# A change to a kernel

A Trainium2 kernel in raw Bass. Each change is traced through the code before it is run; then its result is given, and at the end why.

## The inputs

From the reference program:

~~~python
kernel_name = 'mk_xattn_ffn_d2_seqx_r8_496b78'
~~~

The reference program's inputs, by name, type and shape:

~~~text
x: float32 [64, 64, 256]
ctx_2048: float32 [64, 64, 256]
mask_BxS2_ik0: int32 [64, 64]
L0_xattn_W_q: float32 [64, 512]
L0_xattn_W_kv: float32 [64, 1024]
L0_xattn_W_out: float32 [512, 64]
L0_xattn_b_out: float32 [64]
L0_ffn_gate_w: float32 [16, 256]
L0_ffn_w1: float32 [16, 64, 256]
L0_ffn_w2: float32 [16, 256, 64]
L0_ffn_w3: float32 [16, 64, 256]
L0_ffn_ws_gate: float32 [256, 256]
L0_ffn_ws_up: float32 [256, 256]
L0_ffn_ws_down: float32 [256, 256]
L0_ffn_shared_gate_w: float32 [1, 256]
L1_xattn_Wq: float32 [256, 256]
L1_xattn_bq: float32 [256]
L1_xattn_Wk: float32 [256, 256]
L1_xattn_bk: float32 [256]
L1_xattn_Wv: float32 [256, 256]
L1_xattn_bv: float32 [256]
L1_xattn_Wo: float32 [256, 256]
L1_xattn_bo: float32 [256]
L1_xattn_ln_gamma: float32 [256]
L1_xattn_ln_beta: float32 [256]
L1_xattn_residual_scale: float32 []
L1_ffn_gate_w: float32 [32, 256]
L1_ffn_gate_b: float32 [32]
L1_ffn_w_gate: float32 [32, 256, 128]
L1_ffn_b_gate: float32 [32, 128]
L1_ffn_w_up: float32 [32, 256, 128]
L1_ffn_b_up: float32 [32, 128]
L1_ffn_w_down: float32 [32, 128, 256]
L1_ffn_b_down: float32 [32, 256]
~~~

## The kernel

This version passes the check below. Parts that the changes do not touch are left out, as marked.

~~~python
import concourse.bass as bass
from concourse import mybir
from contextlib import ExitStack
F32 = mybir.dt.float32
BF16 = mybir.dt.bfloat16
I32 = mybir.dt.int32
ALU = mybir.AluOpType
ACT = mybir.ActivationFunctionType
AX = mybir.AxisListType
P = 128
B, S, H = 64, 64, 256
T = B * S
NT = T // P
KT = H // P
EPS = 1e-5
A_HEADS = 8
A_DH = 64
A_N = H
LEAD = 2
class Phase:
    def __init__(self, ctx, nc, name):
        self.ctx, self.nc, self.name = ctx, nc, name
# ... lines 23 to 28 left out
    def sbuf(self, name, shape, dt=F32):
        return self.ctx.enter_context(self.nc.sbuf_tensor(f"{self.name}_{name}", shape, dt))
    def psum(self, name, shape, dt=F32):
        return self.ctx.enter_context(self.nc.psum_tensor(f"{self.name}_{name}", shape, dt))
    def sem(self, name):
        semaphore = self.nc.alloc_semaphore(f"{self.name}_{name}")
        self.semaphores.append(semaphore)
        return semaphore
def setup_attention_weights(nc, ins, sb):
    with ExitStack() as ctx:
        ph = Phase(ctx, nc, "fold")
# ... lines 40 to 43 left out
        ps = ph.psum("ps_fold", [P, 2, A_HEADS * S])
# ... lines 45 to 47 left out
        copied = ph.sem("copied")
        block = ctx.enter_context(nc.Block())
        @block.sync
        def _(sp):
            for c in range(2):
                sp.dma_start(wq[:, :, c, :], ins["wq"]).then_inc(weights_in, 16)
                sp.dma_start(wv[:, :, c, :], ins["wv"]).then_inc(weights_in, 16)
                sp.dma_start(sb["b_out"][c * S:(c + 1) * S, :], ins["b_out"]).then_inc(weights_in, 16)
            sp.dma_start(wk[:, :, :], ins["wk"]).then_inc(weights_in, 16)
            sp.dma_start(wo[:, :, :], ins["wo"]).then_inc(weights_in, 16)
        @block.gpsimd
        def _(pool):
            pool.memset(sb["minus_half"][:, :], -0.5)
            pool.memset(sb["onesf"][:, :], 1.0)
            pool.memset(sb["ident"][:, :], 0.0).then_inc(zeroed, 1)
            pool.wait_ge(zeroed, 1)
            pool.affine_select(out=sb["ident"][:, :], in_=sb["ident"][:, :], compare_op=ALU.not_equal, fill=1.0,
                               base=0, pattern=[[-1, P]], channel_multiplier=1).then_inc(zeroed, 1)
        @block.tensor
        def _(pe):
            pe.wait_ge(weights_in, 16 * 8)
            for h in range(A_HEADS):
                nc.tensor.matmul(ps[:, 0, h * S:(h + 1) * S], wq[:, h, :, :].rearrange("d c s -> d (c s)"),
                                 wk[:, h, :], start=True, stop=True)
            for h in range(A_HEADS):
                last = nc.tensor.matmul(ps[:, 1, h * S:(h + 1) * S], wv[:, h, :, :].rearrange("d c s -> d (c s)"),
                                        wo[:, h, :], start=True, stop=True)
# ... lines 75 to 95 stand in the diff
        xn = ph.sbuf("xn", [P, 2, A_N])
        stats = ph.sbuf("stats", [P, 6])
        mv = ph.sbuf("mean_var", [P, 2])
        vare = ph.sbuf("var_eps", [P, 1])
        rstd = ph.sbuf("rstd", [P, 1])
        q_sb = ph.sbuf("q_sb", [P, 2, A_N])
        prob = ph.sbuf("prob", [P, 2, 4, A_N])
        negmax = ph.sbuf("negmax", [P, 2, 4])
# ... lines 104 to 115 stand in the diff
        q_made, q_ready = ph.sem("q_made"), ph.sem("q_ready")
# ... lines 117 to 145 stand in the diff
            load(0, 1)
            for into, source in later:
# ... lines 148 to 246 stand in the diff
                step_done(act, rsum_ready, it, r - 2)
                for c in range(4):
                    last = nc.scalar.activation(prob[:, r % 2, c, :], ps_s[:, r % 2, c, :], ACT.Exp,
# ... lines 250 to 281 stand in the diff
                nc.vector.bn_aggr(mv[:, :], stats[:, :]).then_inc(ln_steps, 1)
                dve.wait_ge(ln_steps, base + 2)
# ... lines 284 to 292 stand in the diff
                step_done(dve, s_made, it, r)
                step_done(dve, exp_ready, it, r - 2)
                nc.vector.tensor_reduce(negmax[:, r % 2, :], ps_s[:, r % 2, :, :], AX.X, ALU.max,
                                        negate=True).then_inc(max_ready, 1)
            def reciprocals(it, r):
                step_done(dve, exp_ready, it, r)
                step_done(dve, prob_ready, it, r - 2)
# ... lines 300 to 342 stand in the diff
                step_done(pool, rsum_ready, it, r)
                nc.gpsimd.tensor_tensor(prob[:, r % 2, :, :], prob[:, r % 2, :, :],
                                        rsum[:, r % 2, :].unsqueeze(2).to_broadcast([P, 4, A_N]),
# ... lines 346 to 358 stand in the diff
                    step(it, r)
            for r in range(BODY):
                step(NT // 2 - 1, r)
GT = 4
NG = NT // GT
GN = GT * P
# ... lines 365 to 389 left out
def setup_constants(nc, ins, sb, moes):
    m0, m1 = moes
    TERMS = 3
    with ExitStack() as ctx:
        ph = Phase(ctx, nc, "const")
# ... lines 395 to 439 left out
        def _(sp):
            sp.dma_start(rest[:, 0, :], ins["bias_gu1"]).then_inc(bias_in, 16)
            sp.wait_ge(split, 2 * TERMS - 1)
            sp.wait_ge(zeroed, 2)
            sp.dma_start(sb["b_down"][0:m1.E, :], ins["b_down1"]).then_inc(spread, 16)
# ... lines 445 to 447 left out
def block_tables(nc, sb, m, later=(), later_loaded=None):
    E, NB = m.E, m.NB
    with ExitStack() as ctx:
        ph = Phase(ctx, nc, f"{m.name}_tables")
# ... lines 452 to 459 left out
        ps = ph.psum("ps_tables", [P, 4, 512])
# ... lines 461 to 467 left out
        def _(pe):
            nc.tensor.matmul(ps[0:E, 0, 0:1], m.total[:, :], sb["ones"][:, 0:1], start=True, stop=True)
            nc.tensor.matmul(ps[0:1, 1, 0:E], sb["ones"][:, 0:1], m.total[:, :], start=True, stop=True).then_inc(pe_done, 1)
            pe.wait_ge(dve_done, 5)
            nc.tensor.matmul(ps[0:E, 2, 0:1], sb["upto"][0:E, 0:E], blocks[:, :], start=True, stop=True)
            nc.tensor.matmul(ps[:, 2, 128:128 + E], blocks_wide[:, :], sb["before"][0:E, 0:E], start=True, stop=True)\
# ... lines 474 to 476 left out
            nc.tensor.matmul(ps[0:1, 3, 256:256 + NB], blocks[:, :], below[:, :], start=True, stop=True).then_inc(pe_done, 1)
        def pad(eng, first):
            eng.wait_ge(tables_ready, 1)
            with eng.Fori(0, E // 2) as e:
                at = eng.value_load(m.pad_row[0:1, bass.ds(e * 2 + first, 1)], min_val=0, max_val=(E - 1) * m.CAP + T)
                eng.dma_start(m.rows_in[bass.ds(at, P), :], sb["zeros"][:, :]).then_inc(padded[first], 16)
# ... lines 483 to 487 left out
        def _(dve):
            dve.wait_ge(pe_done, 1)
            nc.vector.tensor_scalar(count[:, 0:1], ps[0:E, 0, 0:1], float(P - 1), None, ALU.add).then_inc(dve_done, 1)
            nc.vector.tensor_tensor(m.pad_row[:, :], ps[0:1, 1, 0:E], m.region[0:1, 0, :], ALU.add).then_inc(tables_ready, 1)
# ... lines 492 to 499 left out
            nc.vector.tensor_copy(count[:, 1:2], ps[0:E, 2, 0:1]).then_inc(tables_ready, 1)
# ... lines 501 to 505 left out
            nc.vector.tensor_reduce(esum[:, :], wexp[:, :, :], AX.X, ALU.add).then_inc(dve_done, 1)
# ... lines 507 to 512 left out
            nc.vector.tensor_scalar(m.block_expert[:, :], ps[0:1, 3, 0:NB], float(E - 1), None, ALU.min).then_inc(dve_done, 1)
            nc.vector.tensor_scalar(row[:, 0, :], ps[0:1, 3, 0:NB], float(m.CAP), None, ALU.mult).then_inc(dve_done, 1)
            nc.vector.tensor_tensor(row[:, 1, :], sb["block_iota"][0:1, 0:NB], ps[0:1, 3, 256:256 + NB], ALU.subtract).then_inc(dve_done, 1)
            dve.wait_ge(dve_done, 12)
            nc.vector.scalar_tensor_tensor(out=m.block_row[:, :], in0=row[:, 1, :], scalar=float(P), in1=row[:, 0, :],
                                           op0=ALU.mult, op1=ALU.add).then_inc(dve_done, 1)
# ... lines 519 to 526 left out
def experts(nc, sb, m, w_gu, w_down, bias, up_ones, activate):
    NB, I = m.NB, m.I
    BODY = 4
    NI = NB // (2 * BODY)
    with ExitStack() as ctx:
        ph = Phase(ctx, nc, f"{m.name}_experts")
# ... lines 533 to 540 left out
        ps_y = ph.psum("ps_y", [P, 2, 2, H])
# ... lines 542 to 544 left out
        x_made, x_ready = ph.sem("x_made"), ph.sem("x_ready")
# ... lines 546 to 548 left out
        y_made, y_ready = ph.sem("y_made"), ph.sem("y_ready")
# ... lines 550 to 553 left out
        def done(eng, s, it, r):
            eng.wait_ge(s, it * BODY + (r + 1 + LD))
        def exists(it, r):
            return not isinstance(it, int) or 0 <= it * BODY + r < NB // 2
        def run(eng, step):
            for r in range(-2, BODY + 1):
                step(0, r)
            with eng.Fori(1, NI - 1) as it:
                for r in range(1, BODY + 1):
                    step(it, r)
            for r in range(1, BODY + 1):
                step(NI - 1, r)
        @block.sync
        def _(sp):
            top = m.E * m.CAP + (m.spare - 1) * P
            def load(it, r):
# ... lines 570 to 575 left out
                for b in range(2):
                    sp.dma_start(rows[:, r % BODY, b, :], m.rows_in[bass.ds(at[b], P), :]).then_inc(rows_loaded[r % BODY], 16)
# ... lines 578 to 583 left out
        def _(pe):
            pe.wait_ge(opened, 1)
            loaded = {}
# ... lines 587 to 592 left out
            def step(it, r):
# ... lines 594 to 623 left out
                        last = nc.tensor.transpose(ps_a[0:I, b * P:(b + 1) * P], work[:, r % 2, 3, b, :], sb["ident"][:, :])
                    last.then_inc(at_made, 1)
                if exists(it, r - 1):
# ... lines 627 to 634 left out
                    last.then_inc(y_made, 1)
            run(pe, step)
        @block.scalar
        def _(act):
            act.wait_ge(opened, 1)
            def step(it, r):
                if exists(it, r + 2):
# ... lines 642 to 644 left out
                    nc.scalar.activation(rows_t[:, q % 2, :, :, :], ps_x[:, q % 2, :, :, :], ACT.Copy).then_inc(x_ready, 1)
                if exists(it, r + 1):
                    activate.function(nc, act, done, it, r + 1, ps_gu, work, act_sems)
                if exists(it, r):
                    done(act, at_made, it, r)
                    done(act, y_made, it, r - 2)
                    nc.scalar.activation(act_t[0:I, r % 2, :, :], ps_a[0:I, 0:2 * P].rearrange("p (b t) -> p b t", b=2),
                                         ACT.Copy).then_inc(at_ready, 1)
            run(act, step)
        @block.vector
        def _(dve):
            dve.wait_ge(opened, 1)
            def step(it, r):
                def copy_out():
                    if exists(it, r - 1):
                        q = r - 1
                        done(dve, y_made, it, q)
                        if not (isinstance(it, int) and it * BODY + q < 2):
                            dve.wait_ge(rows_stored[q % 2], it * (8 * BODY) + 16 * (q // 2))
                        nc.vector.tensor_copy(outs[:, q % 2, :, :], ps_y[:, q % 2, :, :]).then_inc(y_ready, 1)
                if exists(it, r + 1):
                    activate.product(nc, dve, done, it, r + 1, ps_gu, work, act_sems, BODY, copy_out)
                else:
                    copy_out()
# ... lines 669 to 728 left out
class Routing:
    def __init__(self, ctx, nc, sb, m, wg, bias):
        ph = Phase(ctx, nc, f"{m.name}_routing")
        E, K = m.E, m.K
        self.nc, self.sb, self.m, self.wg, self.bias = nc, sb, m, wg, bias
# ... lines 734 to 744 left out
        self.ps = ph.psum("ps_logits", [P, 512])
# ... lines 746 to 755 left out
    STEPS = 9
    def step_done(self, dve, it, q, n):
        dve.wait_ge(self.steps, it * (2 * self.STEPS) + (self.STEPS * q + n))
# ... lines 759 to 765 left out
    def choose(self, dve, it, q, done):
        nc, m, K, E = self.nc, self.m, self.m.K, self.m.E
        done(dve, self.logits_made, it, q)
        ps = self.ps[:, 0:GT * self.W].rearrange("p (j e) -> p j e", j=GT)
# ... lines 770 to 802 left out
        nc, sb, m, E = self.nc, self.sb, self.m, self.m.E
# ... lines 804 to 806 left out
            nc.tensor.matmul(out, sb["before"][:, :], self.mask[:, j, :], start=True, stop=False)
# ... lines 808 to 851 left out
def shared_expert(nc, sb, m, w):
    with ExitStack() as ctx:
        ph = Phase(ctx, nc, "shared")
        x_sb = sb["x"]
# ... lines 856 to 859 left out
        xn = ph.sbuf("xn", [P, 2, GT, H])
# ... lines 861 to 866 left out
        ps_o = ph.psum("ps_o", [P, 2, H])
# ... lines 868 to 871 left out
        rstd_ready, xn_ready = ph.sem("rstd_ready"), ph.sem("xn_ready")
# ... lines 873 to 877 left out
        o_made = [ph.sem("o_made0"), ph.sem("o_made1")]
        x_ready = [ph.sem("x_ready0"), ph.sem("x_ready1")]
# ... lines 880 to 882 left out
        def exists(it, q):
            return not isinstance(it, int) or it * 2 + q < NG
# ... lines 885 to 887 left out
            def transposes(it, q):
                done(pe, xn_ready, it, q)
                done(pe, xt_ready, it, q - 1)
                for j in range(GT):
                    for kt in range(KT):
                        last = nc.tensor.transpose(ps_x[:, kt, j * P:(j + 1) * P], xn[:, q % 2, j, kt * P:(kt + 1) * P],
                                                   sb["ident"][:, :])
                last.then_inc(xt_made, 1)
# ... lines 896 to 916 left out
            def step(it, q):
                done(pe, xt_ready, it, q)
                rt.make_logits(pe, it, q, xt[:, q % 2, :, :], done)
                gate_up_half(it, q, 0)
                gate_up_half(it, q, 1)
                rt.make_ranks(pe, it, q, done)
                if exists(it, q + 1):
                    transposes(it, q + 1)
                down(it, q, 0)
                down(it, q, 1)
# ... lines 927 to 941 left out
            def step(it, q):
                done(act, rt.logits_ready, it, q)
                done(act, x_ready[1], it, q - 1)
                nc.scalar.activation(sg[:, :], rt.logits[:, :, m.E], ACT.Sigmoid).then_inc(sg_ready, 1)
                for f in range(2):
                    done(act, gu_made[f], it, q)
                    done(act, h_ready[f], it, q - 1)
                    nc.scalar.activation(silu[:, f, :], ps_gu[:, f, 0, :], ACT.Silu).then_inc(silu_ready[f], 1)
                if exists(it, q + 1):
                    copy_xt(it, q + 1)
# ... lines 952 to 1003 left out
            def step(it, q):
                if exists(it, q + 1):
                    norm_deviation(nc, pool, sb, it, q + 1, vare, rstd, norm_steps, xn_ready, rstd_ready, done)
                if exists(it, q) and not (isinstance(it, int) and it * 2 + q == 0):
                    rt.mark_sent(pool, it, q - 1)
                rt.scatter(pool, it, q, xn[:, q % 2, :, :], range(GT), done)
# ... lines 1010 to 1018 left out
def norm_statistics(nc, dve, x_sb, it, q, stats, mv, vare, norm_steps, passed):
    base = it * 6 + 3 * q
    for j in range(GT):
        last = nc.vector.bn_stats(stats[:, j, :], x_sb[:, bass.ds((it * 2 + q) * GT + j, 1), :].rearrange("p a n -> p (a n)"))
    last.then_inc(norm_steps, 1)
    dve.wait_ge(norm_steps, base + 1)
    dve.sem_inc(passed, 1)
    for j in range(GT):
        last = nc.vector.bn_aggr(mv[:, j, :], stats[:, j, :])
    last.then_inc(norm_steps, 1)
    dve.wait_ge(norm_steps, base + 2)
    nc.vector.tensor_scalar(vare[:, :], mv[:, :, 1], EPS, None, ALU.add).then_inc(norm_steps, 1)
# ... lines 1031 to 1035 left out
def norm_apply(nc, dve, x_sb, it, q, mv, rstd, xn, rstd_ready, xn_ready, done, free):
    done(dve, rstd_ready, it, q)
    free()
    for j in range(GT):
        last = nc.vector.tensor_scalar(xn[:, j, :],
                                       x_sb[:, bass.ds((it * 2 + q) * GT + j, 1), :].rearrange("p a n -> p (a n)"),
                                       mv[:, j, 0:1], rstd[:, j:j + 1], ALU.subtract, ALU.mult)
    last.then_inc(xn_ready, 1)
# ... lines 1044 to 1068 left out
def combine0(nc, sb, m):
    K = m.K
    with ExitStack() as ctx:
        ph = Phase(ctx, nc, "combine0")
# ... lines 1073 to 1095 left out
        def _(dve):
# ... lines 1097 to 1103 left out
            def tile(it, q, j):
# ... lines 1105 to 1110 left out
                for k in range(K):
                    into = x if k == K - 1 else acc[:, j, k % 2, :]
                    add = x if k == 0 else acc[:, j, (k - 1) % 2, :]
# ... lines 1114 to 1132 left out
C_HALF = C_HEADS // KT
VW = C_DH + 1
def attention1(nc, ins, sb, m, w):
    with ExitStack() as ctx:
        ph = Phase(ctx, nc, "attn1")
        x_sb, ident = sb["x"], sb["ident"]
# ... lines 1139 to 1163 left out
        ps_s = ph.psum("ps_s", [P, KT, 512])
# ... lines 1165 to 1169 left out
        loaded = [ph.sem("ct_loaded0"), ph.sem("ct_loaded1")]
# ... lines 1171 to 1185 left out
        BODY = 2 * GT
# ... lines 1187 to 1203 left out
        def run(eng, step):
            for r in range(BODY):
                step(0, r)
            with eng.Fori(1, NG // 2 - 1) as it:
                for r in range(BODY):
                    step(it, r)
            for r in range(BODY + 2 * GT + 2):
                step(NG // 2 - 1, r)
# ... lines 1212 to 1230 left out
        def _(pe):
# ... lines 1232 to 1234 left out
            def values(it, r, u):
                ct_loaded(it, r // GT)
                use_done(pe, bank_free, it, u - 1)
                for kt in range(KT):
                    last = nc.tensor.matmul(ps_q[:, 0:H], ct[:, (r // GT) % 2, kt, (r % GT) * P:(r % GT + 1) * P],
                                            w["v"][:, kt, :], start=(kt == 0), stop=(kt == KT - 1))
                last.then_inc(bank_made, 1)
            def project(it, q, f, u, weights, source):
                use_done(pe, bank_free, it, u - 1)
                for kt in range(KT):
                    last = nc.tensor.matmul(ps_q[:, :], weights[:, kt, f * P:(f + 1) * P], source[:, kt, :],
                                            start=(kt == 0), stop=(kt == KT - 1))
                last.then_inc(bank_made, 1)
# ... lines 1248 to 1265 left out
            def transposes(it, q, source, ready, free, made):
                gdone(pe, ready, it, q)
                for s, d in free:
                    gdone(pe, s, it, q + d)
                for j in range(GT):
                    for kt in range(KT):
                        last = nc.tensor.transpose(ps_x[:, kt, j * P:(j + 1) * P], source[:, j, kt * P:(kt + 1) * P], ident[:, :])
                last.then_inc(made, 1)
# ... lines 1274 to 1280 left out
            def outputs(it, r):
                tdone(pe, exp_ready, it, r)
                use_done(pe, bank_free, it, value_use(r - 2))
                tdone(pe, heads_ready, it, r - 1)
                for h in range(C_HALF):
                    for f in range(KT):
                        hh = f * C_HALF + h
                        last = nc.tensor.matmul(ps_pv[f * S:(f + 1) * S, h * 2 * VW:(h + 1) * 2 * VW],
                                                probs[:, r % 2, f, h * S:(h + 1) * S],
                                                v_bd[:, r % 4, hh, :, :].rearrange("p b d -> p (b d)"), start=True, stop=True)
                last.then_inc(pv_made, 1)
# ... lines 1292 to 1335 left out
        def _(act):
# ... lines 1337 to 1350 left out
            def copy_transposed(it, q, out, made, ready, reader):
                gdone(act, made, it, q)
                reader(it, q)
                last = nc.scalar.activation(out[:, :, :], ps_x[:, :, :], ACT.Copy)
                last.then_inc(ready, 1)
# ... lines 1356 to 1389 left out
        def _(dve):
# ... lines 1391 to 1401 left out
            def copy_values(it, r, u):
                use_done(dve, bank_made, it, u)
                tdone(dve, pv_made, it, r - 4)
                for b in range(2):
                    half = slice(b * S, (b + 1) * S)
                    last = nc.vector.tensor_tensor(v_bd[half, r % 4, :, b, 0:C_DH],
                                                   ps_q[half, 0:H].rearrange("p (h d) -> p h d", h=C_HEADS),
                                                   w["bv"][half, :].rearrange("p (h d) -> p h d", h=C_HEADS), ALU.add)
                last.then_inc(bank_free, 1)
# ... lines 1411 to 1420 left out
            def normalise(it, r):
                tdone(dve, pv_made, it, r)
                ps = ps_pv[:, 0:C_HALF * 2 * VW].rearrange("p (h b v) -> p h b v", h=C_HALF, b=2)
# ... lines 1424 to 1430 left out
            def delta_statistics(it, r):
# ... lines 1432 to 1442 left out
                nc.vector.tensor_scalar(vare_d[:, r % 2:r % 2 + 1], mv_d[:, r % 2, 1:2], w["rs"][:, 1:2], EPS,
                                        ALU.mult, ALU.add).then_inc(steps_d, 1)
            def residual(it, r):
                tile = x_sb[:, bass.ds(it * BODY + r, 1), :].rearrange("p a n -> p (a n)")
                tdone(dve, rstd_d_ready, it, r)
                tdone(dve, xb_ready, it, r)
                tdone(dve, x_ready, it, r - 1)
                nc.vector.scalar_tensor_tensor(out=scaled[:, :], in0=delta[:, r % 2, :], scalar=mv_d[:, r % 2, 0:1],
                                               in1=w["gamma"][:, :], op0=ALU.subtract, op1=ALU.mult).then_inc(scaled_ready, 1)
                tdone(dve, scaled_ready, it, r)
                nc.vector.scalar_tensor_tensor(out=tile, in0=scaled[:, :], scalar=rstd_d[:, r % 2:r % 2 + 1],
                                               in1=xb[:, r % 2, :], op0=ALU.mult, op1=ALU.add).then_inc(x_ready, 1)
# ... lines 1455 to 1496 left out
        def _(pool):
# ... lines 1498 to 1511 left out
            def add_beta(it, r):
                tdone(pool, scaled_ready, it, r - 2)
                tdone(pool, x_ready, it, r - 2)
                nc.gpsimd.tensor_tensor(xb[:, r % 2, :], x_sb[:, bass.ds(it * BODY + r, 1), :].rearrange("p a n -> p (a n)"),
                                        w["beta"][:, :], ALU.add).then_inc(xb_ready, 1)
# ... lines 1517 to 1547 left out
def setup_attention1(nc, ins, sb, w):
    with ExitStack() as ctx:
        ph = Phase(ctx, nc, "setup1")
        mask_i = ph.sbuf("mask_i", [P, NT], I32)
        rs = ph.sbuf("rs_in", [P, 1])
        loaded, steps, masked = ph.sem("weights_loaded"), ph.sem("scale_steps"), ph.sem("mask_steps")
# ... lines 1554 to 1556 left out
        def _(sp):
            for n in names:
                sp.dma_start(w[n][:, :, :], ins["w_" + n]).then_inc(loaded, 16)
            for n in ("bq", "bk"):
                sp.dma_start(w[n][:, :], ins[n]).then_inc(loaded, 16)
            for n in ("bv", "bo", "beta", "gamma", "gate_b"):
                sp.dma_start(w[n][:, :], ins[n].broadcast_to([P, w[n].shape[1]])).then_inc(loaded, 16)
            sp.dma_start(rs[:, :], ins["rs"].broadcast_to([P, 1])).then_inc(loaded, 16)
            sp.dma_start(mask_i[:, :], ins["mask"]).then_inc(loaded, 16)
        @block.vector
        def _(dve):
            dve.wait_ge(loaded, 16 * 14)
# ... lines 1569 to 1593 left out
def combine1(nc, sb, m, out):
    K, E = m.K, m.E
    with ExitStack() as ctx:
        ph = Phase(ctx, nc, "combine1")
# ... lines 1598 to 1604 left out
        ps_t = ph.psum("ps_t", [P, GT, P])
# ... lines 1606 to 1635 left out
                        last = nc.tensor.transpose(ps_t[0:E, j, :], by_expert[:, j, :], sb["ident"][:, :])
# ... lines 1637 to 1644 left out
        def _(act):
            act.wait_ge(opened, 1)
            with act.Fori(0, NG // 2) as it:
                for q in range(2):
                    act.wait_ge(we_t_made, it * 2 + (q + 1))
                    nc.scalar.activation(by_expert_t[0:E, q, :, :], ps_t[0:E, :, :], ACT.Copy).then_inc(we_t_ready, 1)
        @block.vector
        def _(dve):
# ... lines 1653 to 1656 left out
            def stage(it, q):
# ... lines 1658 to 1669 left out
                nc.vector.tensor_reduce(by_expert[:, :, :], weighted[:, :, :].rearrange("p (j k) e -> p j e k", j=GT),
                                        AX.X, ALU.add).then_inc(weight_steps, 1)
            def tile(it, q, j):
# ... lines 1673 to 1679 left out
                nc.vector.tensor_tensor(acc[:, j, 1, :], x, ps_b[:, j, 0:H], ALU.add).then_inc(steps, 1)
# ... lines 1681 to 1699 left out
            dve.wait_ge(used, NT + GT)
        @block.sync
        def _(sp):
# ... lines 1703 to 1707 left out
            sp.wait_ge(stored, 16 * NT)
def build_program(nc, ins, out):
    with ExitStack() as ctx:
# ... lines 1711 to 1714 left out
        sb = dict(x=sbt("x_sb", [P, NT, H]), ident=sbt("ident", [P, P]), minus_half=sbt("minus_half", [P, 1]),
# ... lines 1716 to 1719 left out
                  b_out=sbt("b_out", [P, 1]))
# ... lines 1721 to 1728 left out
        with ExitStack() as layer0:
# ... lines 1730 to 1734 left out
            w_gu0 = sb0("w_gu0", [P, m0.E, KT, 2 * m0.I])
            w_down0 = sb0("w_down0", [P, m0.E, H])
            sb["w_down0"] = w_down0
            later = [(w0["gate"][:, :, :], ins["w0_gate"]), (w0["shared_in"][:, :, :, :], ins["shared_in"]),
                     (w0["shared_out"][:, :, :], ins["shared_out"]), (w_gu0[:, :, :, :], ins["w_gu0"]),
                     (w_down0[0:m0.I, :, :], ins["w_down0"]), (w_down1[:, :, :], ins["w_down1"])]
# ... lines 1741 to 1748 stand in the diff
                later += [(m.rows_in[m.E * m.CAP:m.E * m.CAP + m.spare * P, :].rearrange("(c p) h -> p c h", p=P),
                           sb["zeros"][:, :].unsqueeze(1).to_broadcast([P, m.spare, H])) for m in (m0, m1)]
                attention0(nc, ins, sb, later, later_loaded)
            wait_for(nc, later_loaded, 16 * len(later))
            shared_expert(nc, sb, m0, w0)
            block_tables(nc, sb, m0)
            experts(nc, sb, m0, w_gu0, w_down0, None, None, Swish)
            combine0(nc, sb, m0)
        attention1(nc, ins, sb, m1, w1)
        with nc.sbuf_tensor("w_gu1", [P, m1.E, KT, 2 * m1.I], F32) as w_gu1:
            half = m1.E // 2
            block_tables(nc, sb, m1, [(w_gu1[:, c:c + half, :, :], ins["w_gu1"][:, c:c + half, :, :]) for c in (0, half)],
# ... lines 1761 to 1769 left out
def _heads(w):
    return w.reshape(64, 8, 64).transpose(2, 1, 0)
def _rows(w):
    return w.T.reshape(KT, P, -1).transpose(1, 0, 2)
def _layouts(a):
    import numpy as np
    w_k, w_v = np.split(a["L0_xattn_W_kv"], 2, axis=1)
    e0, e1 = a["L0_ffn_w1"].shape[0], a["L1_ffn_w_gate"].shape[0]
    gu0 = np.concatenate([a["L0_ffn_w1"], a["L0_ffn_w3"]], axis=1).transpose(0, 2, 1)
# ... lines 1779 to 1784 stand in the diff
        "shared_in": np.stack([_rows(a["L0_ffn_ws_gate"]), _rows(a["L0_ffn_ws_up"])], axis=1),
        "shared_out": _rows(a["L0_ffn_ws_down"]),
        "w_gu0": gu0.reshape(e0, KT, P, -1).transpose(2, 0, 1, 3),
        "w_down0": a["L0_ffn_w2"].transpose(2, 0, 1),
        "ctx_t": a["ctx_2048"].reshape(T, H).T.reshape(KT, P, T).transpose(1, 0, 2),
        "mask": a["mask_BxS2_ik0"].reshape(NT, P).T,
        "w_q": _rows(a["L1_xattn_Wq"]), "w_k": _rows(a["L1_xattn_Wk"]), "w_v": _rows(a["L1_xattn_Wv"]),
        "w_o": _rows(a["L1_xattn_Wo"]), "w_gate": _rows(a["L1_ffn_gate_w"]),
        "bq": a["L1_xattn_bq"].reshape(KT, P).T, "bk": a["L1_xattn_bk"].reshape(KT, P).T,
        "bv": a["L1_xattn_bv"].reshape(1, H), "bo": a["L1_xattn_bo"].reshape(1, H),
        "beta": a["L1_xattn_ln_beta"].reshape(1, H), "gamma": a["L1_xattn_ln_gamma"].reshape(1, H),
        "gate_b": a["L1_ffn_gate_b"].reshape(1, -1), "rs": a["L1_xattn_residual_scale"].reshape(1, 1),
        "w_gu1": gu1.reshape(e1, KT, P, -1).transpose(2, 0, 1, 3),
# ... lines 1798 to 1800 left out
def kernel(**inputs):
# ... lines 1802 to 1805 left out
    arrays, ins = {}, {}
    for name, a in _layouts({n: np.asarray(a) for n, a in inputs.items()}).items():
        arrays["in_" + name] = np.ascontiguousarray(a)
        ins[name] = nc.dram_tensor("in_" + name, a.shape, mybir.dt.from_np(a.dtype), kind="ExternalInput").ap()
# ... lines 1810 to 1813 left out
~~~

## The check

Each version is built for the chip and then run in the instruction-level simulator with its race detector on. The run must end, and the outputs must be finite and agree with the reference within bounds. A version can fail by a data race, a semaphore race, a deadlock, NaN or inf, wrong values, a read of memory that it has not written, or a refusal by the build. The simulator fills memory that was never written with NaN and refuses most reads of bytes that still belong to an earlier tile.

## Change 1, to the kernel above

~~~diff
--- before.py
+++ after.py
@@ -75,21 +75,22 @@
             last.then_inc(folded, 1)
         @block.vector
         def _(dve):
-            nc.vector.memset(sb["a_bd"][:, :, :], 0.0).then_inc(copied, 1)
-            nc.vector.memset(sb["ctx_bd"][:, :, :], 0.0).then_inc(copied, 1)
+            nc.vector.memset(sb["a_bd"][:, :, :, :], 0.0).then_inc(copied, 1)
+            nc.vector.memset(sb["ctx_bd"][:, :, :, :], 0.0).then_inc(copied, 1)
             dve.wait_ge(folded, 1)
             dve.wait_ge(copied, 2)
             for c in range(2):
                 half = slice(c * S, (c + 1) * S)
-                nc.vector.tensor_scalar(sb["a_bd"][half, :, half], ps[half, 0, :].rearrange("p (h s) -> p h s", h=A_HEADS),
+                nc.vector.tensor_scalar(sb["a_bd"][half, c, :, :].rearrange("p g n -> p (g n)"), ps[half, 0, :],
                                         float(A_DH) ** -0.5, None, ALU.mult).then_inc(copied, 1)
-            nc.vector.tensor_copy(sb["bv"][:, :], ps[:, 1, :]).then_inc(copied, 1)
-            dve.wait_ge(copied, 5)
+                nc.vector.tensor_copy(sb["bv"][half, :, :],
+                                      ps[half, 1, :].rearrange("p (g c s) -> p g c s", c=2, s=S)[:, :, c, :]).then_inc(copied, 1)
+            dve.wait_ge(copied, 6)
             dve.wait_ge(weights_in, 16 * 8)
 def attention0(nc, ins, sb, later=(), later_written=None):
-    HD = A_HEADS
-    STEPS = NT * HD
-    BODY = 2 * HD
+    STEPS = 8
+    TOTAL = NT * STEPS
+    BODY = 2 * STEPS
     with ExitStack() as ctx:
         ph = Phase(ctx, nc, "attn0")
         x_sb, a_bd, bv, ctx_bd, ident = sb["x"], sb["a_bd"], sb["bv"], sb["ctx_bd"], sb["ident"]
@@ -104,12 +105,13 @@
         sums = ph.sbuf("sums", [P, 2, 4])
         rsum = ph.sbuf("rsum", [P, 2, 4])
         prob_t = ph.sbuf("prob_t", [P, 2, 2, 2, A_N])
-        v_sb = ph.sbuf("v_sb", [P, 2, 2, 2, A_HEADS * S])
+        ctx_keys = ph.sbuf("ctx_keys", [P, 2, 2, 2, S])
+        y_sb = ph.sbuf("y_sb", [P, 4, A_N])
         ps_s = ph.psum("ps_s", [P, 2, 4, A_N])
         ps_t = ph.psum("ps_t", [P, 2, 2, A_N])
-        ps_qv = ph.psum("ps_qv", [P, 2, A_N])
-        ps_o = ph.psum("ps_o", [P, 512])
-        loaded = [ph.sem("pair_loaded0"), ph.sem("pair_loaded1")]
+        ps_qo = ph.psum("ps_qo", [P, 2, A_N])
+        ps_y = ph.psum("ps_y", [P, 512])
+        loaded = [ph.sem("tile_loaded0"), ph.sem("tile_loaded1")]
         ln_steps = ph.sem("ln_steps")
         rstd_ready = ph.sem("rstd_ready")
         xn_ready = ph.sem("xn_ready")
@@ -117,29 +119,41 @@
         s_made, max_ready, exp_ready = ph.sem("s_made"), ph.sem("max_ready"), ph.sem("exp_ready")
         rsum_ready, prob_ready = ph.sem("rsum_ready"), ph.sem("prob_ready")
         t_made, t_ready = ph.sem("t_made"), ph.sem("t_ready")
-        o_made = ph.sem("o_made")
-        v_made, v_ready = ph.sem("v_made"), ph.sem("v_ready")
-        x_ready = ph.sem("x_ready")
+        y_made, y_ready = ph.sem("y_made"), ph.sem("y_ready")
+        o_made, x_ready = ph.sem("o_made"), ph.sem("x_ready")
         opened = ph.sem("opened")
         passed = ph.sem("passed")
         block = ctx.enter_context(nc.Block())
         def step_done(eng, s, it, r):
             eng.wait_ge(s, it * BODY + (r + 1 + LEAD))
-        def pair_done(eng, s, it, q):
+        def two_done(eng, s, it, p):
+            eng.wait_ge(s, it * (BODY // 2) + (p + 1 + LEAD))
+        def tile_done(eng, s, it, q):
             eng.wait_ge(s, it * 2 + (q + 1 + LEAD))
-        def pair_loaded(eng, it, q):
-            eng.wait_ge(loaded[q % 2], it * 48 + 48 * (q // 2 + 1))
+        def tile_loaded(eng, it, q):
+            eng.wait_ge(loaded[q % 2], it * 64 + 64 * (q // 2 + 1))
         def exists(it, r):
-            return not isinstance(it, int) or it * BODY + r < STEPS
+            return not isinstance(it, int) or 0 <= it * BODY + r < TOTAL
+        def run(eng, step):
+            for r in range(2):
+                step(0, r)
+            with eng.Fori(0, NT // 2 - 1) as it:
+                for r in range(2, BODY + 2):
+                    step(it, r)
+            for r in range(2, BODY + 2):
+                step(NT // 2 - 1, r)
         @block.sync
         def _(sp):
             sp.wait_ge(opened, 1)
             def load(it, q):
                 tile = it * 2 + q
                 for c in range(2):
-                    sp.dma_start(ctx_bd[c * S:(c + 1) * S, q % 2, c * A_N:(c + 1) * A_N],
-                                 ins["ctx"][bass.ds(tile * 2 + c, 1), :, :].rearrange("b s n -> (b s) n"))\
+                    sp.dma_start(ctx_bd[c * S:(c + 1) * S, q % 2, :, c * A_N:(c + 1) * A_N],
+                                 ins["ctx"][bass.ds(tile * 2, 2), :, :].rearrange("b s n -> s b n"))\
                       .then_inc(loaded[q % 2], 16)
+                sp.dma_start(ctx_keys[:, q % 2, :, :, :],
+                             ins["ctx_keys"][bass.ds(tile, 1), :, :, :, :].rearrange("a p b k s -> (a p) b k s"))\
+                  .then_inc(loaded[q % 2], 16)
                 sp.dma_start(x_sb[:, bass.ds(tile, 1), :].rearrange("p a n -> p (a n)"),
                              ins["x"][bass.ds(tile * P, P), :]).then_inc(loaded[q % 2], 16)
             load(0, 0)
@@ -148,99 +162,85 @@
                 sp.dma_start(into, source).then_inc(later_written, 16)
             with sp.Fori(0, NT // 2 - 1) as it:
                 for q in range(2):
-                    step_done(sp, s_made, it, q * HD + HD - 1)
+                    step_done(sp, s_made, it, q * STEPS + STEPS - 1)
                     sp.sem_inc(passed, 1)
-                    step_done(sp, v_made, it, q * HD + HD - 1)
+                    step_done(sp, y_made, it, q * STEPS + STEPS - 1)
                     sp.sem_inc(passed, 1)
-                    pair_done(sp, xn_ready, it, q)
+                    tile_done(sp, xn_ready, it, q)
                     sp.sem_inc(passed, 1)
                     load(it, q + 2)
         @block.tensor
         def _(pe):
             pe.wait_ge(opened, 1)
             def queries(it, r):
-                pair_done(pe, xn_ready, it, r // HD)
+                tile_done(pe, xn_ready, it, r // STEPS)
                 step_done(pe, q_ready, it, r - 1)
-                if exists(it, r + 3):
-                    step_done(pe, v_ready, it, max(r + 3, HD - 2) if isinstance(it, int) and it == 0 else r + 3)
-                nc.tensor.matmul(ps_qv[:, 0, :], a_bd[:, r % HD, :], xn[:, (r // HD) % 2, :],
+                if exists(it, r - 7):
+                    two_done(pe, x_ready, it, (r - 7) // 2)
+                nc.tensor.matmul(ps_qo[:, 0, :], a_bd[:, r % 2, r % STEPS // 2, :], xn[:, (r // STEPS) % 2, :],
                                  start=True, stop=True).then_inc(q_made, 1)
             def scores(it, r):
-                pair_loaded(pe, it, r // HD)
+                tile_loaded(pe, it, r // STEPS)
                 step_done(pe, q_ready, it, r)
                 step_done(pe, exp_ready, it, r - 2)
                 for qt in range(2):
-                    last = nc.tensor.matmul(ps_s[:, r % 2, 2 * qt:2 * qt + 2, :].rearrange("p b k -> p (b k)"),
-                                            q_sb[:, r % 2, qt * P:(qt + 1) * P], ctx_bd[:, (r // HD) % 2, :],
+                    last = nc.tensor.matmul(ps_s[:, r % 2, 2 * qt:2 * qt + 2, :].rearrange("p h k -> p (h k)"),
+                                            q_sb[:, r % 2, qt * P:(qt + 1) * P], ctx_bd[:, (r // STEPS) % 2, r % 2, :],
                                             start=True, stop=True)
                 last.then_inc(s_made, 1)
+            def project(it, r):
+                step_done(pe, y_ready, it, r)
+                step_done(pe, q_ready, it, r + 5) if exists(it, r + 5) else None
+                for b in range(2):
+                    last = nc.tensor.matmul(ps_qo[b * S:(b + 1) * S, 1, :], bv[:, r % STEPS // 2, :],
+                                            y_sb[:, (r - 1 + b) % 4, :], start=True, stop=True)
+                last.then_inc(o_made, 1)
             def transposes(it, r):
                 step_done(pe, prob_ready, it, r)
                 step_done(pe, t_ready, it, r - 1)
-                for b in range(2):
+                for h in range(2):
                     for kt in range(2):
                         for qt in range(2):
-                            last = nc.tensor.transpose(ps_t[:, b, kt, qt * P:(qt + 1) * P],
-                                                       prob[:, r % 2, 2 * qt + b, kt * P:(kt + 1) * P], ident[:, :])
+                            last = nc.tensor.transpose(ps_t[:, h, kt, qt * P:(qt + 1) * P],
+                                                       prob[:, r % 2, 2 * qt + h, kt * P:(kt + 1) * P], ident[:, :])
                 last.then_inc(t_made, 1)
-            def outputs(it, r):
-                h, pair = r % HD, r // HD
+            def context_sums(it, r):
                 step_done(pe, t_ready, it, r)
-                if h == 0:
-                    step_done(pe, v_ready, it, pair * HD + HD - 1)
-                    pair_done(pe, x_ready, it, pair - 1)
+                step_done(pe, y_ready, it, r - 1)
                 for kt in range(2):
-                    for b in range(2):
-                        last = nc.tensor.matmul(ps_o[b * S:(b + 1) * S, 0:A_N],
-                                                v_sb[:, pair % 2, b, kt, h * S:(h + 1) * S], prob_t[:, r % 2, b, kt, :],
-                                                start=(h == 0 and kt == 0), stop=(h == HD - 1 and kt == 1))
-                last.then_inc(o_made, 1)
-            def values(it, r):
-                pair_loaded(pe, it, r // HD)
-                step_done(pe, v_ready, it, r - 1)
-                if not (isinstance(it, int) and it * BODY + r < HD - 1):
-                    step_done(pe, q_ready, it, r - 5)
-                b, kt, ch = (r % HD) // 4, (r % HD) // 2 % 2, r % 2
-                nc.tensor.matmul(ps_qv[:, 1, :], ctx_bd[:, (r // HD) % 2, b * A_N + kt * P:b * A_N + (kt + 1) * P],
-                                 bv[:, ch * A_N:(ch + 1) * A_N], start=True, stop=True).then_inc(v_made, 1)
+                    for h in range(2):
+                        last = nc.tensor.matmul(ps_y[h * S:(h + 1) * S, 0:A_N], ctx_keys[:, (r // STEPS) % 2, r % 2, kt, :],
+                                                prob_t[:, r % 2, h, kt, :], start=(kt == 0), stop=(kt == 1))
+                last.then_inc(y_made, 1)
             def step(it, r):
-                if exists(it, r + 7):
-                    values(it, r + 7)
                 if exists(it, r + 3):
                     queries(it, r + 3)
                 if exists(it, r + 2):
                     scores(it, r + 2)
-                transposes(it, r)
-                if r > 0 or not isinstance(it, int) or it > 0:
-                    outputs(it, r - 1)
-            for r in range(HD - 1):
-                values(0, r)
+                if r % 2 == 1 and exists(it, r - 2):
+                    project(it, r - 2)
+                if exists(it, r):
+                    transposes(it, r)
+                if exists(it, r - 1):
+                    context_sums(it, r - 1)
             queries(0, 0)
             queries(0, 1)
             scores(0, 0)
             queries(0, 2)
             scores(0, 1)
-            step(0, 0)
-            with pe.Fori(0, NT // 2 - 1) as it:
-                for r in range(1, BODY + 1):
-                    step(it, r)
-            for r in range(1, BODY):
-                step(NT // 2 - 1, r)
-            outputs(NT // 2 - 1, BODY - 1)
+            run(pe, step)
         @block.scalar
         def _(act):
             act.wait_ge(opened, 1)
-            def copy_values(it, r):
-                b, kt, ch = (r % HD) // 4, (r % HD) // 2 % 2, r % 2
-                step_done(act, v_made, it, r)
-                if r % HD == 0:
-                    step_done(act, o_made, it, (r // HD - 2) * HD + HD - 1) if not (isinstance(it, int) and it * BODY + r < BODY) else None
-                nc.scalar.activation(v_sb[:, (r // HD) % 2, b, kt, ch * A_N:(ch + 1) * A_N], ps_qv[:, 1, :],
-                                     ACT.Copy).then_inc(v_ready, 1)
             def copy_queries(it, r):
                 step_done(act, q_made, it, r)
                 step_done(act, s_made, it, r - 2)
-                nc.scalar.activation(q_sb[:, r % 2, :], ps_qv[:, 0, :], ACT.Copy).then_inc(q_ready, 1)
+                nc.scalar.activation(q_sb[:, r % 2, :], ps_qo[:, 0, :], ACT.Copy).then_inc(q_ready, 1)
+            def copy_sums(it, r):
+                step_done(act, y_made, it, r)
+                if exists(it, r - 4):
+                    two_done(act, o_made, it, (r - 4) // 2)
+                nc.scalar.activation(y_sb[:, r % 4, :], ps_y[:, 0:A_N], ACT.Copy).then_inc(y_ready, 1)
             def exps(it, r):
                 step_done(act, max_ready, it, r)
                 step_done(act, t_made, it, r - 2)
@@ -250,32 +250,25 @@
                                                 bias=negmax[:, r % 2, c:c + 1], accum_out=sums[:, r % 2, c:c + 1])
                 last.then_inc(exp_ready, 1)
             def step(it, r):
+                if exists(it, r - 2):
+                    copy_sums(it, r - 2)
                 if exists(it, r + 3):
                     copy_queries(it, r + 3)
-                if exists(it, r + 7):
-                    copy_values(it, r + 7)
                 if exists(it, r + 2):
                     exps(it, r + 2)
-            for r in range(HD - 1):
-                copy_values(0, r)
             copy_queries(0, 0)
             copy_queries(0, 1)
             exps(0, 0)
             copy_queries(0, 2)
             exps(0, 1)
-            step(0, 0)
-            with act.Fori(0, NT // 2 - 1) as it:
-                for r in range(1, BODY + 1):
-                    step(it, r)
-            for r in range(1, BODY):
-                step(NT // 2 - 1, r)
+            run(act, step)
         @block.vector
         def _(dve):
             dve.wait_ge(opened, 1)
             def norm_statistics(it, q):
                 tile = x_sb[:, bass.ds(it * 2 + q, 1), :].rearrange("p a n -> p (a n)")
                 base = it * 6 + 3 * q
-                pair_loaded(dve, it, q)
+                tile_loaded(dve, it, q)
                 nc.vector.bn_stats(stats[:, :], tile).then_inc(ln_steps, 1)
                 dve.wait_ge(ln_steps, base + 1)
                 dve.sem_inc(passed, 1)
@@ -284,9 +277,9 @@
                 nc.vector.tensor_scalar(vare[:, :], mv[:, 1:2], EPS, None, ALU.add).then_inc(ln_steps, 1)
             def norm_apply(it, q):
                 tile = x_sb[:, bass.ds(it * 2 + q, 1), :].rearrange("p a n -> p (a n)")
-                pair_done(dve, rstd_ready, it, q)
+                tile_done(dve, rstd_ready, it, q)
                 if not (isinstance(it, int) and it * 2 + q < 2):
-                    step_done(dve, q_made, it, (q - 2) * HD + HD - 1)
+                    step_done(dve, q_made, it, (q - 2) * STEPS + STEPS - 1)
                 nc.vector.tensor_scalar(xn[:, q % 2, :], tile, mv[:, 0:1], rstd[:, 0:1],
                                         ALU.subtract, ALU.mult).then_inc(xn_ready, 1)
             def maxima(it, r):
@@ -300,43 +293,41 @@
                 nc.vector.reciprocal(rsum[:, r % 2, :], sums[:, r % 2, :]).then_inc(rsum_ready, 1)
             def copy_transposed(it, r):
                 step_done(dve, t_made, it, r)
-                step_done(dve, o_made, it, r - 2)
+                step_done(dve, y_made, it, r - 2)
                 nc.vector.tensor_copy(prob_t[:, r % 2, :, :, :], ps_t[:, :, :, :]).then_inc(t_ready, 1)
-            def residual(it, q):
-                tile = x_sb[:, bass.ds(it * 2 + q, 1), :].rearrange("p a n -> p (a n)")
-                step_done(dve, o_made, it, q * HD + HD - 1)
-                nc.vector.scalar_tensor_tensor(out=tile, in0=ps_o[:, 0:A_N], scalar=sb["b_out"][:, 0:1], in1=tile,
-                                               op0=ALU.add, op1=ALU.add).then_inc(x_ready, 1)
+            def residual(it, p):
+                tile = x_sb[:, bass.ds(it * 2 + p // 4, 1), :].rearrange("p a n -> p (a n)")
+                two_done(dve, o_made, it, p)
+                two_done(dve, x_ready, it, p - 1)
+                if p % 4 == 3:
+                    nc.vector.scalar_tensor_tensor(out=tile, in0=ps_qo[:, 1, :], scalar=sb["b_out"][:, 0:1], in1=tile,
+                                                   op0=ALU.add, op1=ALU.add).then_inc(x_ready, 1)
+                else:
+                    nc.vector.tensor_tensor(tile, ps_qo[:, 1, :], tile, ALU.add).then_inc(x_ready, 1)
             def step(it, r):
-                if r % HD == 1 and not (isinstance(it, int) and it == 0 and r == 1):
-                    residual(it, r // HD - 1)
                 if exists(it, r + 2):
                     maxima(it, r + 2)
                 if exists(it, r + 1):
                     reciprocals(it, r + 1)
-                copy_transposed(it, r)
-                if r % HD == 1 and exists(it, r + HD):
-                    norm_statistics(it, r // HD + 1)
-                if r % HD == 3 and exists(it, r + HD):
-                    norm_apply(it, r // HD + 1)
+                if r % 2 == 1 and exists(it, r - 2):
+                    residual(it, (r - 3) // 2)
+                if exists(it, r):
+                    copy_transposed(it, r)
+                if r % STEPS == 1 and exists(it, r + STEPS):
+                    norm_statistics(it, r // STEPS + 1)
+                if r % STEPS == 3 and exists(it, r + STEPS):
+                    norm_apply(it, r // STEPS + 1)
             norm_statistics(0, 0)
             norm_apply(0, 0)
             maxima(0, 0)
             maxima(0, 1)
             reciprocals(0, 0)
-            step(0, 0)
-            step(0, 1)
-            with dve.Fori(0, NT // 2 - 1) as it:
-                for r in range(2, BODY + 2):
-                    step(it, r)
-            for r in range(2, BODY):
-                step(NT // 2 - 1, r)
-            residual(NT // 2 - 1, 1)
-            pair_done(dve, x_ready, NT // 2 - 1, 1)
+            run(dve, step)
+            two_done(dve, x_ready, NT // 2 - 1, BODY // 2 - 1)
         @block.gpsimd
         def _(pool):
             for s in (rstd_ready, xn_ready, q_made, q_ready, s_made, max_ready, exp_ready, rsum_ready, prob_ready,
-                      t_made, t_ready, o_made, v_made, v_ready, x_ready):
+                      t_made, t_ready, o_made, y_made, y_ready, x_ready):
                 pool.sem_inc(s, LEAD)
             pool.sem_inc(opened, 1)
             def normalise(it, r):
@@ -346,13 +337,13 @@
                                         ALU.mult).then_inc(prob_ready, 1)
             def inverse_deviation(it, q):
                 pool.wait_ge(ln_steps, it * 6 + 3 * (q + 1))
-                pair_done(pool, xn_ready, it, q - 1)
+                tile_done(pool, xn_ready, it, q - 1)
                 nc.gpsimd.tensor_tensor(rstd[:, :], vare[:, :], sb["minus_half"][:, :], ALU.pow)\
                     .then_inc(rstd_ready, 1)
             def step(it, r):
                 normalise(it, r)
-                if r % HD == 2 and exists(it, r + HD):
-                    inverse_deviation(it, r // HD + 1)
+                if r % STEPS == 2 and exists(it, r + STEPS):
+                    inverse_deviation(it, r // STEPS + 1)
             inverse_deviation(0, 0)
             with pool.Fori(0, NT // 2 - 1) as it:
                 for r in range(BODY):
@@ -1741,8 +1732,8 @@
             with ExitStack() as attention:
                 def sba(name, shape):
                     return attention.enter_context(nc.sbuf_tensor(name, shape, F32))
-                sb.update(a_bd=sba("a_bd", [P, A_HEADS, P]), bv=sba("bv", [P, A_HEADS * S]),
-                          ctx_bd=sba("ctx_bd", [P, 2, 2 * A_N]))
+                sb.update(a_bd=sba("a_bd", [P, 2, A_HEADS // 2, P]), bv=sba("bv", [P, A_HEADS // 2, S]),
+                          ctx_bd=sba("ctx_bd", [P, 2, 2, 2 * A_N]))
                 setup_attention_weights(nc, ins, sb)
                 setup_constants(nc, ins, sb, (m0, m1))
                 setup_attention1(nc, ins, sb, w1)
@@ -1779,6 +1770,7 @@
     gu1 = np.concatenate([a["L1_ffn_w_gate"], a["L1_ffn_w_up"]], axis=2)
     return {
         "x": a["x"].reshape(T, H), "ctx": a["ctx_2048"],
+        "ctx_keys": a["ctx_2048"].reshape(NT, 2, S, KT, P).transpose(0, 4, 1, 3, 2),
         "wq": _heads(a["L0_xattn_W_q"]), "wk": _heads(w_k), "wv": _heads(w_v),
         "wo": a["L0_xattn_W_out"].reshape(8, 64, 64).transpose(1, 0, 2), "b_out": a["L0_xattn_b_out"].reshape(64, 1),
         "w0_gate": _rows(np.concatenate([a["L0_ffn_gate_w"], a["L0_ffn_shared_gate_w"]])),
~~~

### Trace

1. Hunks in order.
- Fold block: `a_bd` becomes [P,2,4,128], `ctx_bd` [P,2,2,512], `bv` [P,4,64]; `copied` goes up to 6.
- Constants: `STEPS = 8`, `TOTAL = 256`, `BODY = 16`.
- Buffers: `v_sb` goes; `ctx_keys` (2 KiB) and `y_sb` (4 KiB) come; `ps_qv`/`ps_o` become `ps_qo`/`ps_y`.
- Semaphores: `v_*` go, `y_*` come; `o_made` and `x_ready` count pairs of steps through `two_done`.
- SP: four DMAs per tile, waits scaled by 64.
- PE: new `queries`, `project`, `context_sums`; `values` and `outputs` go.
- ACT: `copy_sums` replaces `copy_values`.
- DVE: `residual` once per two steps.
- Pool: lead list and renames.
- Host: the `a_bd`/`bv`/`ctx_bd` allocations and a new input `ctx_keys`.

2. Fold values. `ps[half, 0, :]` holds, for rows (c, s), head h at columns h*64. It goes to `a_bd[half, c, :, :]` as (g n), 512 columns, so g holds heads 2g and 2g+1. The other half of each `a_bd[:, c]` stays zero from the memset. `bv[half c, g]` takes head 2g+c through `[:, :, c, :]`, shape [64,4,64] on both sides. The increments are 2 + 2*2 = 6, matching `wait_ge(copied, 6)`. PSUM is read by VectorE and all outputs are in SBUF, which is legal.

3. Mathematics of a step. Step r means batch r%2 and head pair r%8//2. `queries` gives q on rows (h, s) from the 128 rows of `xn`, of which only the batch's half counts. `scores` multiplies by `ctx_bd[:, slot, r%2, :]`. Is that block diagonal over heads with the same batch? The DMA for c writes partitions c*64.. and columns c*256.., both batches through "b s n -> s b n": yes, and the off blocks keep the memset zero. Output is 512 fp32, one bank. `context_sums` contracts over 128 keys; `ctx_keys` from reshape (NT,2,S,KT,P) and transpose (0,4,1,3,2) gives [NT,P,2,KT,S], key kt*128+p, matching `prob_t[:, r%2, h, kt, :]`. The kt groups for h=0 and h=1 interleave in one bank, but on partitions 0-63 and 64-127, different quadrants, so `start` of one does not clear the other. `project` contracts over (h, s) with `bv[:, g, :]`; for b=0 it takes slot (r-1)%4 and for b=1 slot r%4, the right batches. Values agree with the old sum over heads; `b_out` is added once, at p%4 == 3.

4. Loop coverage. `run` does r=0,1 at it=0, then it=0..14 with r=2..17, then it=15 with r=2..17, global steps 0..257. Step 256 holds `context_sums`(255) and step 257 `project`(255), `copy_sums`(255) and residual p=(17-3)//2=7. Residual count is 32*4=128; the last wait is 15*8+7+1+2=130 = 128+2. Dynamic `exists` is always true; the highest use is 14*16+17+8=249, in range. `queries(it,5)` at it=0 waits x_ready for 0+(-1+1+2)=2, met by the lead. `copy_sums(it,0)` waits o_made for 1, also met.

5. Loads. DMAs per tile: 2+1+1=4, so 64, the constant in `tile_loaded`. `ctx_bd` slot reuse waits `s_made` of the tile's last step; `ctx_keys` reuse waits `y_made` of the same step. `context_sums` has no wait of its own on `loaded`, but `scores` of the same step waited on the PE queue earlier. Tile index in the Fori reaches 31, and `bass.ds(62, 2)` ends at 64. Each slot's load starts only after the readers of the previous one, so no increment of a later load can meet an earlier wait.

6. Shared bank `ps_qo`: 2*256*4 = 2 KiB, one bank, with ACT reading half 0 and DVE reading half 1. The Trainium skill's PSUM page counts even read against read by two engines there as a collision. Can they overlap? Take pair p. `project`(2p+1) sits in PE step 2p+3 behind `queries`(2p+6), and waits q_ready(2p+6), so ACT's copy has finished. The next query, 2p+7, waits `two_done(x_ready, (2p+7-7)//2 = p)`, so the residual read is over before PE writes again, and ACT's next copy waits for that query. The order is strict: query, ACT copy, project, DVE read, query.

7. The tail has no queries after 255. `project`(251) has no r+5, but `scores`(255) just before it waited q_ready(255). `project`(253), in step 255, prints no wait on x_ready for pair 125. Is residual 125 finished? DVE runs it in step 253 before `copy_transposed`(253); PE waited t_ready(253) in `context_sums`(253) at step 254. The skill makes VectorE a strict FIFO whose next operation starts after the pipe drains, so that later increment covers the earlier read. `project`(255) is covered the same way by t_ready(255) in step 256.

8. `y_sb` slots. `copy_sums`(4) writes slot 0 and waits o_made pair 0 (value 3), which read slots 0 and 1; r=5 gives the same pair, r=6 gives pair 1. Read after write: `project` waits y_ready(r), and ACT order covers r-1. `ps_y` reuse waits y_ready(r-1). `prob_t` reuse waits y_made(r-2).

9. Residual chain: `two_done(x_ready, p-1)` orders the read-modify-write of the tile on DVE; for p=0 it names the previous tile's last. `norm_apply` of tile Q runs at step 8Q-5, before the first residual of Q at 8Q+3. One PSUM input only.

10. Deadlock. In step r, PE `project`(r-2) needs y_ready(r-2), first in ACT step r, which needs y_made(r-2) from PE step r-1; and q_ready(r+3), made from a query already issued, with s_made(r+1) from step r-1. `context_sums`(r-1) needs t_ready(r-1), after the residual in DVE step r-1, whose o_made comes from PE step r-1. ACT step r-1 ends in `exps`(r+1), needing max_ready(r+1), first in DVE step r-1, and t_made(r-1). Query 2p+7 in step 2p+4 needs a DVE residual of step 2p+3, behind `reciprocals`(2p+4), fed by ACT step 2p+2. Every dependence points backwards.

11. Space. PSUM is 4+2+1+1 = 8 banks. SBUF loses 16 KiB of `v_sb` and gains 6 KiB, plus 4 KiB in `ctx_bd`, minus 1 KiB in `bv`: less in attention, 3 KiB more during setup, whose total cannot be formed. The lead list names all 15 semaphores waited with `LEAD`.

12. No fault follows from the printed lines. The riskiest access is DVE's read of `ps_qo[:, 1, :]` beside PE writes and ACT reads in the same bank; it is closed by `two_done(pe, x_ready, it, (r - 7) // 2)` and by the q_ready(r+5) wait in `project`, with t_ready at the tail. The forecast is a pass.

Verdict before the run: it passes the check (chance of passing: 87 in 100).

### Result

The version passed the check.

## Why change 1 passed

A near version deadlocked:

~~~text
DeadlockException: Deadlock detected!
simulate(): machine quiescent with 10 timeline(s) still parked — deadlock:
  Core 0: DVE waits for PE, PE waits for DVE.
  The program has branches, so an instruction said to be still to come may never run.
  Core 0: DVE is stuck at I-1881 (EventSemaphore, just before kernel.py:288): attn0_s_made (Sem108) is 7 and must be >= 8. PE I-469 (Matmult, kernel.py:187) adds 1 on each pass of its loop, and PE is stuck in that loop at I-497; 27 more instructions would add to it.
[cut]
~~~

From that version to this one:

~~~diff
--- before.py
+++ after.py
@@ -176,6 +176,6 @@
                 tile_done(pe, xn_ready, it, r // STEPS)
                 step_done(pe, q_ready, it, r - 1)
-                if exists(it, r - 5):
-                    two_done(pe, x_ready, it, (r - 6) // 2)
+                if exists(it, r - 7):
+                    two_done(pe, x_ready, it, (r - 7) // 2)
                 nc.tensor.matmul(ps_qo[:, 0, :], a_bd[:, r % 2, r % STEPS // 2, :], xn[:, (r // STEPS) % 2, :],
                                  start=True, stop=True).then_inc(q_made, 1)
@@ -239,5 +239,5 @@
             def copy_sums(it, r):
                 step_done(act, y_made, it, r)
-                if exists(it, r - 3):
+                if exists(it, r - 4):
                     two_done(act, o_made, it, (r - 4) // 2)
                 nc.scalar.activation(y_sb[:, r % 4, :], ps_y[:, 0:A_N], ACT.Copy).then_inc(y_ready, 1)
~~~

The easiest place to break was reuse of the `ps_qo` bank: queries in half 0, projections in half 1, read by ACT and DVE. PE issues `queries(2p+6)`, then `scores(2p+5)`, then `project(2p+1)` in one step. A query may therefore wait only for residuals whose project came earlier.

The near version waited for `(r - 6) // 2`. At query 6 that is pair 0, `x_ready` >= 3, yet `project(1)` stands later in the same PE step. `scores(5)` stands behind the query too, so `s_made` stays at 2 + 5 = 7, while DVE's `maxima(5)` needs 8 and stands before residual 0. This gives the printed pair, "DVE waits for PE, PE waits for DVE". The message does not name PE's semaphore; `x_ready` is the likely one.

`two_done(pe, x_ready, it, (r - 7) // 2)` makes query 6 wait for pair -1 (value 2) and query 7 for pair 0. The bank stays guarded: `project(2p+1)` waits for `q_ready` of 2p+6, and query 2p+7 waits for residual p. The deciding rule is in-order issue on each engine, from the code and the message; the skill's PSUM page supplies the bank collision rule. The guard changes, including the one in `copy_sums`, select the same calls in both versions.

The trace in hindsight. The forecast was right. Step 6 decided it, with the backward check in step 10. One claim in step 7 is false: "whose next operation starts after the pipe drains". The VectorE page says that an operation that is not held starts earlier, and that the drain is no visibility fence; the strict FIFO order, which the PSUM page states, is all that supports the tail argument. Step 10's "Every dependence points backwards" is true, but it left out `queries(2p+6)` and `maxima(2p+5)`, the very places where the near version closed its cycle. The other counts recompute: 249, 128 residuals, 130, 8 banks, 15 semaphores. The pass settles the simulated order at the tail and the SBUF space left open in step 11; the tail's order on a chip was not run. No step rested on left-out lines.

To carry over. When a wait guards a PSUM bank shared by two products of one PE queue, list that queue's order within a step and check, for even and odd indices alike, that the awaited result comes from an instruction issued before the wait.
